# A change to a kernel

A Trainium2 kernel in Tile for eight cores. Each change is traced through the code before it is run; then its result is given, and at the end why.

## The reference

~~~python
import numpy as np
import jax
import jax.numpy as jnp
def _softmax(x, axis=-1):
    return jax.nn.softmax(x, axis=axis)
def _gelu(x):
    return jax.nn.gelu(x, approximate=True)
def _silu(x):
    return jax.nn.silu(x)
def _sigmoid(x):
    return jax.nn.sigmoid(x)
def _layernorm(x, axis=-1, eps=1e-05):
    m = jnp.mean(x, axis=axis, keepdims=True)
    v = jnp.var(x, axis=axis, keepdims=True)
    return (x - m) / jnp.sqrt(v + eps)
def _scatter_add(tgt, idx, src, axis=0):
    return tgt.at[idx].add(src)
def _segment_sum(src, seg, n):
    return jax.ops.segment_sum(src, seg, n)
kernel_name = 'mk_recurrent_d1_jaxref_r8_319757'
def setup_float32(seed: int=0):
    np.random.seed(seed)
    _w = jnp.asarray
    def _L0_attn_setup():
        import jax, jax.numpy as jnp
        import numpy as np
        D_MODEL = 128
        N_SCALES = 2
        R_MIN, R_MAX = (0.9, 0.999)
        TH_MIN, TH_MAX = (0.01, 1.0)
        B, S, D_IN = (4, 512, 128)
        D_PER = D_MODEL // N_SCALES
        def _scan_op(q_i, q_j):
            a_i, b_i = q_i
            a_j, b_j = q_j
            return (a_i * a_j, a_j * b_i + b_j)
        key = jax.random.key(0)
        ks = jax.random.split(key, 16)
        scale = 1.0 / np.sqrt(D_IN)
        inp = {'x': jax.random.normal(ks[0], (B, S, D_IN), jnp.float32)}
        k = 1
        for i in range(N_SCALES):
            inp[f'W_re{i}'] = jax.random.normal(ks[k], (D_IN, D_PER), jnp.float32) * scale
            k += 1
            inp[f'b_re{i}'] = jnp.zeros((D_PER,), jnp.float32)
            inp[f'W_im{i}'] = jax.random.normal(ks[k], (D_IN, D_PER), jnp.float32) * scale
            k += 1
            inp[f'b_im{i}'] = jnp.zeros((D_PER,), jnp.float32)
        inp['W_gate'] = jax.random.normal(ks[k], (D_MODEL, D_MODEL), jnp.float32) * (1.0 / np.sqrt(D_MODEL))
        inp['b_gate'] = jnp.zeros((D_MODEL,), jnp.float32)
        return inp
    _L0_attn_in = _L0_attn_setup()
    def _L0_ffn_setup():
        import jax, jax.numpy as jnp
        import numpy as np
        B, T, D = (1, 128, 128)
        E, S, H = (8, 2, 512)
        key = jax.random.key(0)
        kx, kg, k1, k2, k3 = jax.random.split(key, 5)
        X = jax.random.normal(kx, (B, T, D), jnp.float32)
        Wg = jax.random.normal(kg, (D, E), jnp.float32) * 0.02
        bg = jnp.zeros((E,), jnp.float32)
        W1 = jax.random.normal(k1, (E, D, H), jnp.float32) * 0.02
        W3 = jax.random.normal(k3, (E, D, H), jnp.float32) * 0.02
        W2 = jax.random.normal(k2, (E, H, D), jnp.float32) * 0.02
        return {'X': X, 'Wg': Wg, 'bg': bg, 'W1': W1, 'W2': W2, 'W3': W3}
    _L0_ffn_in = _L0_ffn_setup()
    _d = {'L0_attn_x': _L0_attn_in['x'], 'L0_attn_W_re0': _L0_attn_in['W_re0'], 'L0_attn_b_re0': _L0_attn_in['b_re0'], 'L0_attn_W_im0': _L0_attn_in['W_im0'], 'L0_attn_b_im0': _L0_attn_in['b_im0'], 'L0_attn_W_re1': _L0_attn_in['W_re1'], 'L0_attn_b_re1': _L0_attn_in['b_re1'], 'L0_attn_W_im1': _L0_attn_in['W_im1'], 'L0_attn_b_im1': _L0_attn_in['b_im1'], 'L0_attn_W_gate': _L0_attn_in['W_gate'], 'L0_attn_b_gate': _L0_attn_in['b_gate'], 'L0_ffn_Wg': _L0_ffn_in['Wg'], 'L0_ffn_bg': _L0_ffn_in['bg'], 'L0_ffn_W1': _L0_ffn_in['W1'], 'L0_ffn_W2': _L0_ffn_in['W2'], 'L0_ffn_W3': _L0_ffn_in['W3']}
    _x0 = _d['L0_attn_x']
    _d['L0_attn_x'] = jax.random.normal(jax.random.fold_in(jax.random.key(0), 1), (16, 256, 128), dtype=_x0.dtype)
    del _x0
    return _d
def reference_float32(L0_attn_x, L0_attn_W_re0, L0_attn_b_re0, L0_attn_W_im0, L0_attn_b_im0, L0_attn_W_re1, L0_attn_b_re1, L0_attn_W_im1, L0_attn_b_im1, L0_attn_W_gate, L0_attn_b_gate, L0_ffn_Wg, L0_ffn_bg, L0_ffn_W1, L0_ffn_W2, L0_ffn_W3):
    def _L0_attn_ref(x, W_re0, b_re0, W_im0, b_im0, W_re1, b_re1, W_im1, b_im1, W_gate, b_gate):
        import jax, jax.numpy as jnp
        import numpy as np
        D_MODEL = 128
        N_SCALES = 2
        R_MIN, R_MAX = (0.9, 0.999)
        TH_MIN, TH_MAX = (0.01, 1.0)
        B, S, D_IN = (4, 512, 128)
        D_PER = D_MODEL // N_SCALES
        def _scan_op(q_i, q_j):
            a_i, b_i = q_i
            a_j, b_j = q_j
            return (a_i * a_j, a_j * b_i + b_j)
        r_vals = np.linspace(R_MAX, R_MIN, N_SCALES)
        th_vals = np.linspace(TH_MIN, TH_MAX, N_SCALES)
        Ws = [(W_re0, b_re0, W_im0, b_im0), (W_re1, b_re1, W_im1, b_im1)]
        h_scales = []
        for i in range(N_SCALES):
            r = float(r_vals[i])
            theta = float(th_vals[i])
            a_c = np.complex64(r * np.exp(1j * theta))
            W_re, b_re, W_im, b_im = Ws[i]
            b = (x @ W_re + b_re + 1j * (x @ W_im + b_im)).astype(jnp.complex64) * (1.0 - r)
            a = jnp.full(b.shape, a_c, dtype=jnp.complex64)
            _, h = jax.lax.associative_scan(_scan_op, (a, b), axis=1)
            h_scales.append(h.real)
        h = jnp.concatenate(h_scales, axis=-1)
        gate = jax.nn.sigmoid(h @ W_gate + b_gate)
        return gate * h
    def _L0_ffn_ref(X, Wg, bg, W1, W2, W3):
        import jax, jax.numpy as jnp
        import numpy as np
        B, T, D = (1, 128, 128)
        E, S, H = (8, 2, 512)
        logits = jnp.einsum('btd,de->bte', X, Wg) + bg
        topv, topi = jax.lax.top_k(logits, S)
        w = jax.nn.softmax(topv, axis=-1)
        xs = X[:, :, None, :] * w[..., None]
        out = X
        for e in range(E):
            h = jax.nn.silu(jnp.einsum('btsd,dh->btsh', xs, W1[e])) * jnp.einsum('btsd,dh->btsh', xs, W3[e])
            y = jnp.einsum('btsh,hd->btsd', h, W2[e])
            mask = (topi == e)[..., None]
            out = out + jnp.where(mask, y, 0.0).sum(axis=2)
        return out
    x = L0_attn_x
    xn = _layernorm(x, axis=-1)
    s = _L0_attn_ref(xn, L0_attn_W_re0, L0_attn_b_re0, L0_attn_W_im0, L0_attn_b_im0, L0_attn_W_re1, L0_attn_b_re1, L0_attn_W_im1, L0_attn_b_im1, L0_attn_W_gate, L0_attn_b_gate)
    g = _silu(_L0_ffn_ref(xn, L0_ffn_Wg, L0_ffn_bg, L0_ffn_W1, L0_ffn_W2, L0_ffn_W3))
    x = x + s * g
    return x
_drawn_inputs = setup_float32
def setup_float32(seed=0):
    import zlib
    import numpy as np
    out = dict(_drawn_inputs(seed))
    spreads = {'L0_attn_b_re0': (0.0, 0.8),
     'L0_attn_b_im0': (0.0, 0.8),
     'L0_attn_b_re1': (0.0, 0.8),
     'L0_attn_b_im1': (0.0, 0.8),
     'L0_attn_b_gate': (0.0, 0.8),
     'L0_ffn_bg': (0.0, 0.8)}
    factors = {'L0_attn_W_re0': 8.0,
     'L0_attn_W_im0': 8.0,
     'L0_attn_W_gate': 8.0,
     'L0_ffn_Wg': 8.0,
     'L0_ffn_W1': 8.0,
     'L0_ffn_W2': 8.0,
     'L0_ffn_W3': 8.0}
    for name, (base, spread) in spreads.items():
        noise = np.random.default_rng([zlib.crc32(name.encode()), seed]).standard_normal(out[name].shape)
        drawn = base * np.exp(spread * noise) if base else spread * noise
        out[name] = jnp.asarray(drawn.astype(out[name].dtype))
    for name, factor in factors.items():
        out[name] = (out[name] * factor).astype(out[name].dtype)
    return out
def setup_inputs():
    return {k: jnp.asarray(v).astype(jnp.bfloat16) for k, v in setup_float32(0).items()}
def reference(**inputs):
    out = reference_float32(**{k: v.astype(jnp.float32) for k, v in inputs.items()})
    return jax.tree.map(lambda v: v.astype(jnp.bfloat16), out)
~~~

## The kernel

This version passes the check below.

~~~python
import ml_dtypes
import numpy as np
from concourse import bass, dve_ops, mybir
from concourse.libnrt import (
    PhysicalAddress,
    get_dma_mask_from_physical,
    logical_to_physical_core_id,
)
AF = mybir.ActivationFunctionType
OP = mybir.AluOpType
AX = mybir.AxisListType
BF = mybir.dt.bfloat16
F16 = mybir.dt.float16
F32 = mybir.dt.float32
I32 = mybir.dt.int32
U16 = mybir.dt.uint16
ET = mybir.EngineType
E, D, H = 8, 128, 512
CAP = 256
PADC = 264
BIG = 3.38e38
RND16 = 1.5 * 2.0 ** 27
R_SC = (0.999, 0.9)
TH_SC = (0.01, 1.0)
GRP = ((0, 2), (2, 4), (4, 6), (6, 8))
def input_shard_spec():
    return {"L0_attn_x": (("core_a", "core_b", "hbm"), None, None)}
def _scan_consts():
    p = np.arange(128)
    out = np.zeros((128, 4, 3, 128))
    for s in range(2):
        r, th = R_SC[s], TH_SC[s]
        for i, d in enumerate((-1, 0, 1)):
            k = 2 * (p[None, :] - p[:, None]) + d
            mag = np.where(k >= 0, 0.5 * (1 - r) * r ** np.maximum(k, 0), 0.0)
            out[:, 2 * s, i] = mag * np.cos(th * k)
            out[:, 2 * s + 1, i] = -mag * np.sin(th * k)
    return out.reshape(128, -1).astype(ml_dtypes.bfloat16)
def kernel(tc, ins, outs):
    nc = tc.nc
    out = outs[0]
    P = "L0_attn_"
    x = ins[P + "x"]
    tt_d = nc.inline_tensor(_scan_consts(), name="k_scan")
    pe, act, dve, pool, sp = nc.tensor, nc.scalar, nc.vector, nc.gpsimd, nc.sync
    with (
        tc.sbuf_pool(name="sb", bufs=1) as sb,
        tc.sbuf_pool(name="wk", bufs=5) as wk,
        tc.psum_pool(name="psa", bufs=2) as psA,
        tc.psum_pool(name="psb", bufs=3) as psB,
        tc.psum_pool(name="psy", bufs=1) as psY,
        tc.psum_pool(name="psx", bufs=1) as psX,
    ):
        x_sb = sb.tile([128, 4, 128], BF, name="x_sb")
        recv = [sb.tile([128, 8, 256], BF, name=f"recv{h}") for h in range(2)]
        ctx = tc.manual_schedule(engines={ET.PE, ET.Activation, ET.DVE, ET.Pool})
        ctx.__enter__()
        zero = sb.tile([128, 512], BF, name="zero")
        dve.memset(zero[:], 0.0)
        dif_i = sb.tile([128, 128], I32, name="dif_i")
        pool.iota(dif_i[:], [[1, 128]], base=0, channel_multiplier=-1)
        tie = sb.tile([128, 4, E], I32, name="tie")
        pool.iota(tie[:], [[0, 4], [-1, E]], base=7, channel_multiplier=0)
        e2_i = sb.tile([128, 4, E], I32, name="e2_i")
        pool.iota(e2_i[:], [[0, 4], [2, E]], base=0, channel_multiplier=0)
        eb_i = sb.tile([128, 16], I32, name="eb_i")
        pool.iota(eb_i[:], [[0, 2], [256, E]], base=0, channel_multiplier=0)
        val_i = sb.tile([128, 8], I32, name="val_i")
        pool.iota(val_i[:], [[256, 2], [0, 2], [128, 2]], base=0, channel_multiplier=1)
        it_i = sb.tile([128, 128], I32, name="it_i")
        pool.iota(it_i[:], [[0, 8], [1, 16]], base=0, channel_multiplier=0)
        col_i = sb.tile([128, 128], I32, name="col_i")
        pool.iota(col_i[:], [[16, 128]], base=0, channel_multiplier=0)
        blk_i = sb.tile([128, 8], I32, name="blk_i")
        pool.iota(blk_i[:], [[-16, 8]], base=0, channel_multiplier=1)
        eye = sb.tile([128, 128], BF, name="eye")
        dve.tensor_scalar(eye[:], dif_i[:], 0.0, None, OP.is_equal)
        cen = sb.tile([128, 128], BF, name="cen")
        dve.tensor_scalar(cen[:], dif_i[:], 0.0, 1.0 / 128, OP.is_equal, OP.subtract)
        low = sb.tile([128, 128], BF, name="low")
        dve.tensor_scalar(low[:], dif_i[:], 0.0, None, OP.is_gt)
        one = sb.tile([128, 128], BF, name="one")
        dve.memset(one[:], 1.0)
        eb = sb.tile([128, 4 * E], BF, name="eb")
        dve.tensor_copy(eb[:], e2_i[:].rearrange("p a b -> p (a b)"))
        m75 = sb.tile([128, 4 * E], BF, name="m75")
        dve.memset(m75[:], -7.5 / 128)
        val = sb.tile([128, 8], F32, name="val")
        dve.tensor_copy(val[:], val_i[:])
        it16 = sb.tile([128, 128], F16, name="it16")
        dve.tensor_scalar(it16[:], it_i[:], 7.5, None, OP.subtract)
        col16 = sb.tile([128, 128], F16, name="col16")
        dve.tensor_copy(col16[:], col_i[:])
        eye, cen, low, one = eye[:], cen[:], low[:], one[:]
        it16, col16 = it16[:], col16[:]
        with tc.collective(
            replica_groups=[list(range(8))], shared_outs=[r[:] for r in recv], sems=2
        ) as cc:
            sp.dma_start(
                out=x_sb[:].rearrange("p (b c) d -> p b (c d)", c=2),
                in_=x.rearrange("b (p c) d -> p b (c d)", c=2),
            )
            act.preload_act_table_set("sqrt_and_others")
            wg = sb.tile([128, E], BF, name="wg")
            act.dma_start(out=wg[:], in_=ins["L0_ffn_Wg"][:, :])
            bg = sb.tile([128, E], BF, name="bg")
            act.dma_start(out=bg[:], in_=ins["L0_ffn_bg"][:].partition_broadcast(128))
            wb = sb.tile([128, 4, 64], BF, name="wb")
            bb = sb.tile([128, 4, 64], BF, name="bb")
            pool.memset(bb[:], 0.0)
            names = ("re0", "im0", "re1", "im1")
            for i, nm in enumerate(names):
                pool.dma_start(out=wb[:, i, :], in_=ins[P + "W_" + nm][:, :])
            w1 = sb.tile([128, E, H], BF, name="w1")
            w3 = sb.tile([128, E, H], BF, name="w3")
            w2 = sb.tile([128, E, 4, D], BF, name="w2")
            W1, W3 = (ins["L0_ffn_" + k].rearrange("e d h -> d e h") for k in ("W1", "W3"))
            W2 = ins["L0_ffn_W2"].rearrange("e (p j) d -> p e j d", j=4)
            tt = sb.tile([128, 4, 384], BF, name="tt")
            wgate = sb.tile([128, 128], BF, name="wgate")
            bgate = sb.tile([128, 128], BF, name="bgate")
            pool.memset(bgate[:], 0.0)
            def load_w(lo, hi):
                sl = slice(lo, hi)
                sp.dma_start(out=w1[:, sl], in_=W1[:, sl])
                sp.dma_start(out=w3[:, sl], in_=W3[:, sl])
                sp.dma_start(out=w2[:, sl], in_=W2[:, sl])
            load_w(0, 1)
            load_w(1, 2)
            load_w(2, 4)
            for i, nm in enumerate(names):
                sp.dma_start(out=bb[0:1, i, :], in_=ins[P + "b_" + nm][:].unsqueeze(0))
            load_w(4, 6)
            load_w(6, 8)
            sp.dma_start(out=tt[:].rearrange("p a b -> p (a b)"), in_=tt_d[:, :])
            sp.dma_start(out=wgate[:], in_=ins[P + "W_gate"][:, :])
            sp.dma_start(out=bgate[0:1], in_=ins[P + "b_gate"][:].unsqueeze(0))
            rpe = [pe.shape_register(i) for i in range(16)]
            ract = [[act.shape_register(2 * i + k) for k in range(2)] for i in range(16)]
            rdve = [[dve.shape_register(2 * i + k) for k in range(2)] for i in range(16)]
            kpe = [pe.to_reg(1)]
            kact = [act.to_reg(v) for v in (1, 2, CAP, PADC)]
            kdve = [dve.to_reg(v) for v in (1, 2, CAP, PADC)]
            why = "counts of at most 256 tokens and their prefix sums, by construction"
            def load(row, eng, mx, mn):
                return nc.values_load_multi_w_load_instructions(
                    row[0:1, :], engines=(eng,), min_val=mn, max_val=mx,
                    skip_runtime_bounds_check_because=why)[1]
            def shapes(eng, regs, k, cnt, lo_, hi_):
                for i in range(lo_, hi_, 2):
                    eng.move_shape(regs[i] + regs[i + 1],
                                   [[(k[0], cnt[j]), (s, k[1]), (k[0], k[0]), (k[0], k[0])]
                                    for j in (i, i + 1) for s in k[2:]])
            eps = sb.tile([128, 1], F32, name="eps")
            dve.memset(eps[:], 1e-5)
            idx = [sb.tile([128, 4, 34], U16, name=f"idx{b}") for b in range(2)]
            idy = [sb.tile([128, 34], U16, name=f"idy{b}") for b in range(2)]
            yall = [sb.tile([128, 768], BF, name=f"yall{b}") for b in range(2)]
            y_ps = [psY.tile([128, 512], F32, name=f"y_ps{k}") for k in range(2)]
            def warm(n_):
                for k in range(n_):
                    pe.matmul(y_ps[k % 2][:], zero[:, 0:128], zero[:])
            warm(4)
            rst = sb.tile([128, 2, E], F32, name="rst")
            pool.memset(rst[:], 1.0)
            pool.memset(rst[:, :, 0:1], 0.0)
            for b in range(2):
                pool.memset(idx[b][:, :, 32:34], 0)
                pool.memset(idy[b][:, 32:34], 0)
            pool.memset(yall[0][:], 0.0)
            ps_xt = psB.tile([128, 512], BF, name="ps_xt", tag="B")
            for c in range(4):
                pe.transpose(ps_xt[:, c * 128:(c + 1) * 128], x_sb[:, c, :], eye)
            ps_wg = psB.tile([128, E], F32, name="ps_wg", tag="B")
            pe.matmul(ps_wg[:], cen, wg[:])
            xt = sb.tile([128, 512], BF, name="xt")
            warm(2)
            for i in range(2):
                act.copy(xt[:, i * 256:(i + 1) * 256], ps_xt[:, i * 256:(i + 1) * 256])
            st = sb.tile([128, 4, 6], F32, name="st")
            mv = sb.tile([128, 4, 2], F32, name="mv")
            wghl = sb.tile([128, 2, E], BF, name="wghl")
            for c in range(3):
                dve.bn_stats(st[:, c, :], x_sb[:, c, :])
            dve.tensor_copy(wghl[:, 0, :], ps_wg[:])
            dve.bn_stats(st[:, 3, :], x_sb[:, 3, :])
            dve.tensor_tensor(wghl[:, 1, :], ps_wg[:], wghl[:, 0, :], OP.subtract)
            for c in range(4):
                dve.bn_aggr(mv[:, c, :], st[:, c, :])
            ps_l = psB.tile([128, 4, E], F32, name="ps_l", tag="B")
            for c in range(4):
                for k in range(2):
                    pe.matmul(ps_l[:, c, :], xt[:, c * 128:(c + 1) * 128], wghl[:, k, :],
                              start=(k == 0), stop=(k == 1))
            sd = sb.tile([128, 4, 1], F32, name="sd")
            act.activation(sd[:], mv[:, :, 1:2], AF.Sqrt, bias=eps[:])
            act.preload_act_table_set("silu_and_others")
            rstd = sb.tile([128, 4, 1], F32, name="rstd")
            dve.reciprocal(rstd[:], sd[:])
            nmr = sb.tile([128, 2], F32, name="nmr")
            xn = sb.tile([128, 4, 128], BF, name="xn")
            for c in range(2):
                pool.tensor_scalar(xn[:, c, :], x_sb[:, c, :], mv[:, c, 0:1], rstd[:, c, :],
                                   OP.subtract, OP.mult)
            l0 = sb.tile([128, 4, E], F32, name="l0")
            dve.tensor_tensor(l0[:], ps_l[:], rstd[:].to_broadcast([128, 4, E]), OP.mult)
            dve.scalar_tensor_tensor(nmr[:], mv[:, 2:4, 0], -1.0, rstd[:, 2:4, 0], OP.mult, OP.mult)
            for c in range(2, 4):
                act.activation(xn[:, c, :], x_sb[:, c, :], AF.Identity, bias=nmr[:, c - 2:c - 1],
                               scale=rstd[:, c, :])
            l1 = sb.tile([128, 4, E], F32, name="l1")
            dve.tensor_tensor(l1[:], l0[:], bg[:].unsqueeze(1).to_broadcast([128, 4, E]), OP.add)
            lg = sb.tile([128, 4, E], F32, name="lg")
            dve.scalar_tensor_tensor(lg[:].bitcast(I32), l1[:].bitcast(I32), -8, tie[:],
                                     OP.bitwise_and, OP.bitwise_or)
            m8 = sb.tile([128, 4, 8], F32, name="m8")
            for c in range(4):
                dve.max(m8[:, c, :], lg[:, c, :])
            mk = sb.tile([128, 4, E], BF, name="mk")
            dve.tensor_tensor(mk[:], lg[:], m8[:, :, 1:2].to_broadcast([128, 4, E]), OP.is_ge)
            ps_r = psB.tile([128, 4, E], F32, name="ps_r", tag="B")
            warm(5)
            pe.matmul(ps_r[:].rearrange("p c e -> p (c e)"), one, eb[:], start=True, stop=False)
            pe.matmul(ps_r[:].rearrange("p c e -> p (c e)"), one, m75[:], start=False, stop=False)
            pe.matmul(ps_r[:].rearrange("p c e -> p (c e)"), low,
                      mk[:].rearrange("p c e -> p (c e)"), start=False, stop=False)
            mk4 = mk[:].rearrange("p (b c) e -> p b c e", c=2)
            pe.matmul(ps_r[:].rearrange("p (b c) e -> p b c e", c=2)[:, :, 1, :], one,
                      mk4[:, :, 0, :], start=False, stop=True)
            ps_c = psB.tile([128, 2, E], F32, name="ps_c", tag="B")
            for c in range(2):
                pe.matmul(ps_c[:], one, mk4[:, :, c, :], start=(c == 0), stop=(c == 1))
            warm(1)
            dm = sb.tile([128, 4], F32, name="dm")
            dve.tensor_tensor(dm[:], m8[:, :, 0], m8[:, :, 1], OP.subtract)
            th = sb.tile([128, 4], F32, name="th")
            act.activation(th[:], dm[:], AF.Tanh, scale=0.5)
            oh = sb.tile([128, 2, 4, E], BF, name="oh")
            dve.tensor_tensor(
                oh[:], lg[:].unsqueeze(1).to_broadcast([128, 2, 4, E]),
                m8[:, :, 0:2].rearrange("p q k -> p k q").unsqueeze(3).to_broadcast([128, 2, 4, E]),
                OP.is_equal)
            pr = sb.tile([128, 2, 4, E], F32, name="pr")
            dve.tensor_tensor(pr[:], oh[:], ps_r[:].unsqueeze(1).to_broadcast([128, 2, 4, E]), OP.mult)
            nrow = sb.tile([1, 16], U16, name="nrow")
            dve.tensor_scalar(nrow[:], ps_c[0:1].rearrange("p b e -> p (b e)"), 1.0, None, OP.max)
            pos = sb.tile([128, 8], F32, name="pos")
            dve.tensor_reduce(pos[:], pr[:].rearrange("p k q e -> p (k q) e"), AX.X, OP.add)
            wt = sb.tile([128, 2, 4], F32, name="wt")
            dve.tensor_scalar(wt[:, 0, :], th[:], 0.5, 0.5, OP.mult, OP.add)
            hi = sb.tile([128, 8], F32, name="hi")
            dve.tensor_scalar(hi[:], pos[:], RND16, RND16, OP.add, OP.subtract)
            dve.tensor_scalar(wt[:, 1, :], th[:], -0.5, 0.5, OP.mult, OP.add)
            lo = sb.tile([128, 8], F32, name="lo")
            dve.tensor_tensor(lo[:], pos[:], hi[:], OP.subtract)
            av = sb.tile([128, 8, 128], F16, name="av")
            ob = sb.tile([128, 8, 128], F16, name="ob")
            obc = sb.tile([128, 2, 2, 32], F16, name="obc")
            xw = sb.tile([128, 2, 4, 128], BF, name="xw")
            xwt = [sb.tile([128, 512], BF, name=f"xwt{b}") for b in range(2)]
            xs = [[sb.tile([128, 516], BF, name=f"xs{b}{g}") for g in range(4)] for b in range(2)]
            def weigh(b, eng, c, k):
                q = 2 * b + c
                if eng is act:
                    act.activation(xw[:, k, q, :], xn[:, q, :], AF.Copy, scale=wt[:, k, q:q + 1])
                else:
                    eng.tensor_scalar(xw[:, k, q, :], xn[:, q, :], wt[:, k, q:q + 1], None, OP.mult)
            def weigh_t(b, pool_=psX, tag="X"):
                ps = pool_.tile([128, 2, 2, 128], BF, name="ps_xw", tag=tag)
                for c in range(2):
                    for k in range(2):
                        pe.transpose(ps[:, k, c, :], xw[:, k, 2 * b + c, :], eye)
                return ps
            KC = ((0, 0), (0, 1), (1, 0), (1, 1))
            def kq(b, k, c):
                return k * 4 + 2 * b + c
            def put(b, lo_, hi_, ps):
                dve.tensor_copy(idx[b][:, lo_:hi_, 0:32], ps[:].rearrange("p (g w) -> p g w", w=32))
            def index_a(b, sel_=KC):
                for k, c in sel_:
                    q = kq(b, k, c)
                    dve.tensor_scalar(av[:, q, :], it16, lo[:, q:q + 1], None, OP.is_equal)
            def index_b(b, lo_, hi_, sel_=KC):
                cs_ = slice(lo_ * 32, hi_ * 32)
                for k, c in sel_:
                    q = kq(b, k, c)
                    dve.tensor_scalar(ob[:, q, cs_], col16[:, cs_], hi[:, q:q + 1], val[:, q:q + 1],
                                      OP.is_equal, OP.mult)
            def index_m(b, lo_, hi_):
                ps = psX.tile([128, (hi_ - lo_) * 32], F32, name="ps_i", tag="X")
                cs_ = slice(lo_ * 32, hi_ * 32)
                for n_, (k, c) in enumerate(KC):
                    q = kq(b, k, c)
                    pe.matmul(ps[:], av[:, q, :], ob[:, q, cs_], start=(n_ == 0), stop=(n_ == 3))
                return ps
            def gather(b, lo_, hi_):
                for g in range(lo_, hi_):
                    pool.indirect_copy(xs[b][g][:], xwt[b][:], idx[b][:, g, 0:33], True)
            obq = obc[:].rearrange("p k c w -> p (k c) w")
            q0 = lambda t: t[:].rearrange("p (k b c) -> p k b c", k=2, b=2)[:, :, 0, :]
            dve.tensor_tensor(obc[:], col16[:, 0:32].unsqueeze(1).unsqueeze(1).to_broadcast([128, 2, 2, 32]),
                              q0(hi).unsqueeze(3).to_broadcast([128, 2, 2, 32]), OP.is_equal)
            weigh(0, pool, 0, 1)
            weigh(0, act, 0, 0)
            weigh(0, act, 1, 0)
            weigh(0, act, 1, 1)
            weigh(1, pool, 0, 0)
            weigh(1, pool, 0, 1)
            index_a(0)
            dve.tensor_tensor(obc[:], obc[:], q0(val).unsqueeze(3).to_broadcast([128, 2, 2, 32]), OP.mult)
            ndve = load(nrow, ET.DVE, CAP, 1)
            shapes(dve, rdve, kdve, ndve, 0, 2)
            ps_xn = psB.tile([128, 512], BF, name="ps_xn", tag="B")
            for c in range(4):
                pe.transpose(ps_xn[:, c * 128:(c + 1) * 128], xn[:, c, :], eye)
            xnt = sb.tile([128, 512], BF, name="xnt")
            warm(1)
            ps_xw0 = weigh_t(0, psA, "A")
            xv = lambda b, k: xwt[b][:].rearrange("p (k c) -> p k c", k=2)[:, k, :]
            act.copy(xv(0, 0), ps_xw0[:, 0].rearrange("p c w -> p (c w)"))
            ps_i0 = psB.tile([128, 32], F32, name="ps_i", tag="B")
            for n_, (k, c) in enumerate(KC):
                pe.matmul(ps_i0[:], av[:, kq(0, k, c), :], obq[:, n_, :], start=(n_ == 0), stop=(n_ == 3))
            put(0, 0, 1, ps_i0)
            dve.tensor_copy(xv(0, 1), ps_xw0[:, 1].rearrange("p c w -> p (c w)"))
            gather(0, 0, 1)
            act.copy(xnt[:], ps_xn[:])
            npe = load(nrow, ET.PE, CAP, 1)
            for i in range(0, 16, 4):
                pe.move_shape(rpe[i:i + 4], [[(kpe[0], npe[j])] + [(kpe[0], kpe[0])] * 3 for j in range(i, i + 4)])
            nact = load(nrow, ET.Activation, CAP, 1)
            shapes(act, ract, kact, nact, 0, 4)
            index_b(0, 1, 4)
            bt = sb.tile([128, 4, 256], BF, name="bt")
            ps_bt = {}
            def bt_mm(i, pool_, tag):
                ps_b = ps_bt[i] = pool_.tile([128, 2, 256], F32, name="ps_b", tag=tag)
                for cc_ in range(2):
                    c = 2 * i + cc_
                    pe.matmul(ps_b[:, cc_, :], xnt[:, c * 128:(c + 1) * 128],
                              wb[:].rearrange("p a b -> p (a b)"), start=True, stop=False)
                    pe.matmul(ps_b[:, cc_, :], one, bb[:].rearrange("p a b -> p (a b)"),
                              start=False, stop=True)
            def bt_cp(i):
                act.copy(bt[:, 2 * i:2 * i + 2], ps_bt[i][:])
            h2 = sb.tile([128, 2, 256], BF, name="h2")
            ps_h = {}
            def conv(b, s):
                if b == 0 and s == 0:
                    ps_h[0] = psX.tile([128, 2, 256], F32, name="ps_h", tag="X")
                o = ps_h[0][s * 64:(s + 1) * 64, b, :]
                n_ = 0
                for ri in range(2):
                    k = 2 * s + ri
                    for c in range(2):
                        pe.matmul(o, bt[:, 2 * b + c, k * 64:(k + 1) * 64],
                                  tt[:, k, (1 - c) * 128:(1 - c) * 128 + 256],
                                  start=(n_ == 0), stop=(n_ == 3))
                        n_ += 1
            def conv2():
                act.copy(h2[:], ps_h[0][:])
            hbg = sb.tile([128, 128], BF, name="hbg")
            tg = sb.tile([128, 2, 256], BF, name="tg")
            s_g = sb.tile([128, 2, 2, 128], BF, name="s_g")
            ps_g = {}
            def gate():
                ps_g[0] = psX.tile([128, 4, 128], F32, name="ps_g", tag="X")
                for q in range(4):
                    pe.matmul(ps_g[0][:, q, :], h2[:, q // 2, (q % 2) * 128:(q % 2 + 1) * 128], wgate[:],
                              start=True, stop=False)
                    pe.matmul(ps_g[0][:, q, :], one, hbg[:], start=False, stop=True)
            def gate_a():
                act.activation(tg[:].rearrange("p b w -> p (b w)"), ps_g[0][:].rearrange("p q d -> p (q d)"), AF.Tanh)
            ps_s = {}
            def gate_t():
                ps_s[0] = psX.tile([128, 512], BF, name="ps_t", tag="X")
                for q in range(4):
                    pe.transpose(ps_s[0][:, q * 128:(q + 1) * 128],
                                 h2[:, q // 2, (q % 2) * 128:(q % 2 + 1) * 128], eye)
            def gate_s():
                dve.scalar_tensor_tensor(s_g[:].rearrange("p b c d -> p (b c d)"),
                                         tg[:].rearrange("p b w -> p (b w)"), 1.0, ps_s[0][:], OP.add, OP.mult)
            dif = sb.tile([128, 2, 2, E], F32, name="dif")
            dsel = sb.tile([128, 2, 4, E], F32, name="dsel")
            dps = sb.tile([128, 8], F32, name="dps")
            cps = sb.tile([128, 8], F32, name="cps")
            cbk = sb.tile([128, 8, 8], F16, name="cbk")
            blk_f = sb.tile([128, 8], I32, name="blk_f")
            blk = sb.tile([128, 8], F32, name="blk")
            sel_i = sb.tile([128, 128], I32, name="sel_i")
            sel = sb.tile([128, 128], F16, name="sel")
            def compact(step):
                if step == -2:
                    dve.tensor_scalar(hbg[:], bgate[:], 0.5, None, OP.mult)
                    dve.tensor_scalar(blk_f[:], blk_i[:], 4, None, OP.arith_shift_right)
                    dve.tensor_scalar(sel_i[:], dif_i[:], 15, None, OP.bitwise_and)
                elif step == -1:
                    dve.tensor_scalar(blk[:], blk_f[:], 0.0, None, OP.is_equal)
                    dve.tensor_scalar(sel[:], sel_i[:], 0.0, None, OP.is_equal)
                elif step == 0:
                    be = lambda t: t.rearrange("p (b o e) -> p b o e", b=2, o=1).to_broadcast([128, 2, 2, E])
                    dve.tensor_tensor(dif[:], be(off[:]), be(eb_i[:]), OP.subtract)
                elif step == 1:
                    dve.tensor_tensor(dsel[:], oh[:],
                                      dif[:].rearrange("p b c e -> p (b c) e").unsqueeze(1).to_broadcast([128, 2, 4, E]),
                                      OP.mult)
                elif step == 2:
                    dve.tensor_reduce(dps[:], dsel[:].rearrange("p k q e -> p (k q) e"), AX.X, OP.add)
                elif step == 3:
                    dve.scalar_tensor_tensor(cps[:], dps[:], 7.5, pos[:], OP.add, OP.add)
                elif step == 4:
                    dve.tensor_tensor(cbk[:], cps[:].unsqueeze(2).to_broadcast([128, 8, 8]),
                                      blk[:].unsqueeze(1).to_broadcast([128, 8, 8]), OP.mult)
                elif step == 5:
                    ps_j = ps_s["j"] = psX.tile([128, 2, 2, 16], F32, name="ps_j", tag="X")
                    pe.matmul(ps_j[:].rearrange("p k b c -> p (k b c)"), sel[:],
                              cbk[:].rearrange("p q w -> p (q w)"))
                else:
                    ps_j = ps_s["j"]
                    for b in range(2):
                        dve.tensor_copy(idy[b][:, 0:32].rearrange("p (k c) -> p k c", k=2), ps_j[:, :, b, :])
            inc = sb.tile([128, 16], F32, name="inc")
            off = sb.tile([128, 16], F32, name="off")
            orow = sb.tile([1, 16], U16, name="orow")
            def offsets():
                dve.tensor_tensor_scan(inc[:], rst[:].rearrange("p b e -> p (b e)"),
                                       ps_c[:].rearrange("p b e -> p (b e)"), 0.0, OP.mult, OP.add)
                dve.tensor_tensor(off[:], inc[:], ps_c[:].rearrange("p b e -> p (b e)"), OP.subtract)
                dve.tensor_copy(orow[:], off[0:1, :])
            units = [(b, e) for b in range(2) for e in range(E)]
            hid = {}
            def up(i, jp):
                b, e = units[i]
                g = e // 2
                xe = xs[b][g][:, (e - GRP[g][0]) * CAP:(e - GRP[g][0] + 1) * CAP].shape_from_register(rpe[i])
                pa = psA.tile([128, 2, CAP], F32, name="pa", tag="A")
                pb = psB.tile([128, 2, CAP], F32, name="pb", tag="B")
                for w, pt in ((w1, pa), (w3, pb)):
                    we = w[:, e, :].rearrange("d (p j) -> d j p", j=4)
                    for jj in range(2):
                        pe.matmul(pt[:, jj, :].shape_from_register(rpe[i]), we[:, 2 * jp + jj, :], xe)
                sa = wk.tile([128, 2, PADC], BF, name="sa")
                act.activation(sa[:, :, 0:CAP].shape_from_register(ract[i][1]),
                               pa[:].shape_from_register(ract[i][0]), AF.Silu)
                hd = wk.tile([128, 2, PADC], BF, name="hd")
                dve.custom_op(dve_ops.TENSOR_MUL_SAT,
                              out=hd[:, :, 0:CAP].shape_from_register(rdve[i][1]),
                              in0=pb[:].shape_from_register(rdve[i][0]),
                              in1=sa[:, :, 0:CAP].shape_from_register(rdve[i][1]),
                              s0=BIG, s1=-BIG)
                hid[i, jp] = hd
            def down(i, jp):
                b, e = units[i]
                hd = hid.pop((i, jp))
                yp = y_ps[i % 2][:, 0:CAP]
                for jj in range(2):
                    j = 2 * jp + jj
                    pe.matmul(yp.shape_from_register(rpe[i]), w2[:, e, j, :],
                              hd[:, jj, 0:CAP].shape_from_register(rpe[i]),
                              start=(j == 0), stop=(j == 3))
                if jp == 1:
                    act.copy(yall[b][:, bass.ds(oact[i], CAP)], yp)
            ygs, accs, sgs = {}, {}, {}
            def fin_gather(h):
                yg = ygs[h] = sb.tile([128, 516], BF, name=f"yg{h}")
                pool.indirect_copy(yg[:], yall[h][:, 0:512], idy[h][:, 0:33], True)
            def fin_acc(h):
                yg = ygs[h]
                acc = accs[h] = psB.tile([128, 2, 128], F32, name="acc", tag="B")
                pe.matmul(acc[:], eye, xn[:, 2 * h:2 * h + 2, :], start=True, stop=False)
                for c in range(2):
                    for k in range(2):
                        o = k * 256 + c * 128
                        pe.matmul(acc[:, c, :], yg[:, o:o + 128], eye, start=False, stop=(c + k == 2))
            def fin_silu(h):
                g = sgs[h] = wk.tile([128, 2, 128], BF, name="g")
                act.activation(g[:], accs[h][:], AF.Silu)
            def fin_send(h):
                g = sgs[h]
                sg = wk.tile([128, 2, 128], BF, name="sg")
                dve.tensor_tensor(sg[:], g[:], s_g[:, h], OP.mult)
                mine = sb.tile([128, 256], BF, name=f"mine{h}")
                dve.tensor_tensor(mine[:].rearrange("p (c d) -> p c d", c=2), sg[:],
                                  x_sb[:, 2 * h:2 * h + 2, :], OP.add)
                rows = out[:, :, :].rearrange("(r h) (p c) d -> h p r (c d)", h=2, c=2)[h]
                for arm in tc.SwitchCoreId([ET.Pool, ET.SP], n=256):
                    me = arm.logical % 8
                    base = arm.logical - me
                    ph = int(arm) % 128
                    if me == 0:
                        tot = 0
                        for r in range(1, 8):
                            src = logical_to_physical_core_id(base + r, arm.node_id_4, trn_type="TRN2")
                            tot += bin(get_dma_mask_from_physical(src, ph)).count("1")
                        cc.wait_entry_barrier(synchronizes=[recv[h][:]])
                        cc.wait_inc(cc.sems[h], tot, acquire=[recv[h][:]])
                        sp.dma_start(out=rows[:, 0, :], in_=mine[:])
                        sp.dma_start(out=rows[:, 1:, :], in_=recv[h][:, 1:, :])
                    else:
                        dst = logical_to_physical_core_id(base, arm.node_id_4, trn_type="TRN2")
                        pa = PhysicalAddress.from_phys(dst, node_id=arm.node_id_4)
                        cc.remote_dma(recv[h][:, me, :], mine[:], remote_sem=cc.sems[h],
                                      pid=pa.pnc, routing_id=pa.rid,
                                      dma_engine_mask=get_dma_mask_from_physical(ph, dst))
            tmp = {}
            def sh(eng, i):
                shapes(*((act, ract, kact, nact) if eng is act else (dve, rdve, kdve, ndve)), i, i + 2)
            def xw1_t():
                tmp["xw1"] = weigh_t(1)
            def xw1_cp():
                act.copy(xwt[1][:], tmp["xw1"][:].rearrange("p k c w -> p (k c w)"))
            def idx_m():
                tmp["i1"] = index_m(1, 0, 4)
            def idx_put():
                put(1, 0, 4, tmp["i1"])
                gather(1, 0, 4)
            plan = {
                0: lambda: (bt_cp(0), weigh(1, dve, 1, 0), sh(dve, 2)),
                1: lambda: (weigh(1, dve, 1, 1), index_a(1, KC[:1])),
                2: lambda: index_a(1, KC[1:]),
                3: lambda: (xw1_t(), index_b(1, 0, 4, KC[:2]), sh(act, 4), sh(dve, 4)),
                4: lambda: (xw1_cp(), index_b(1, 0, 4, KC[2:])),
                5: lambda: (sh(act, 6), sh(dve, 6)),
                6: lambda: idx_m(),
                7: lambda: (idx_put(), sh(act, 8), sh(dve, 8)),
                8: lambda: compact(-2),
                9: lambda: (bt_mm(1, psX, "X"), compact(-1), sh(act, 10), sh(dve, 10)),
                10: lambda: (bt_cp(1), compact(0)),
                11: lambda: (compact(1), sh(act, 12), sh(dve, 12)),
                12: lambda: compact(2),
                13: lambda: (compact(3), sh(act, 14), sh(dve, 14)),
                14: lambda: compact(4),
                15: lambda: compact(5),
                16: lambda: compact(6),
                17: lambda: conv(0, 0),
                18: lambda: conv(0, 1),
                19: lambda: (conv(1, 0), fin_gather(0)),
                20: lambda: conv(1, 1),
                21: lambda: conv2(),
                23: lambda: gate(),
                24: lambda: gate_a(),
                25: lambda: (gate_t(), fin_acc(0)),
                26: lambda: (gate_s(), fin_silu(0)),
                27: lambda: fin_send(0),
            }
            bt_mm(0, psB, "B")
            tmp["i0"] = index_m(0, 1, 4)
            put(0, 1, 4, tmp["i0"])
            offsets()
            gather(0, 1, 4)
            halves = [(i, jp) for i in range(len(units)) for jp in range(2)]
            LAG = 3
            for t in range(len(halves) + LAG):
                if t < len(halves):
                    i, jp = halves[t]
                    up(i, jp)
                    plan.get(t, lambda: None)()
                if t == 2:
                    oact = load(orow, ET.Activation, 512, 0)
                if t >= LAG:
                    down(*halves[t - LAG])
            fin_gather(1)
            fin_acc(1)
            fin_silu(1)
            fin_send(1)
            ctx.__exit__(None, None, None)
~~~

## The check

Each version is built for the chip and then run in the instruction-level simulator with its race detector on. The run must end, and the outputs must be finite and agree with the reference within bounds. A version can fail by a data race, a semaphore race, a deadlock, NaN or inf, wrong values, a read of memory that it has not written, or a refusal by the build. The simulator fills memory that was never written with NaN and refuses most reads of bytes that still belong to an earlier tile. Tile gives a tile its slot at its first write; tiles of one tag take their slots in the order in which the code first writes them, while other ready work may be reordered; a deadlock over slots is found when the kernel is built.

## Change 1, to the kernel above

~~~diff
--- before.py
+++ after.py
@@ -85,12 +85,22 @@
         dve.tensor_copy(eb[:], e2_i[:].rearrange("p a b -> p (a b)"))
         m75 = sb.tile([128, 4 * E], BF, name="m75")
         dve.memset(m75[:], -7.5 / 128)
+        eb75 = sb.tile([128, 16], F32, name="eb75")
+        dve.tensor_scalar(eb75[:], eb_i[:], 7.5, None, OP.subtract)
         val = sb.tile([128, 8], F32, name="val")
         dve.tensor_copy(val[:], val_i[:])
         it16 = sb.tile([128, 128], F16, name="it16")
         dve.tensor_scalar(it16[:], it_i[:], 7.5, None, OP.subtract)
         col16 = sb.tile([128, 128], F16, name="col16")
         dve.tensor_copy(col16[:], col_i[:])
+        blk_f = sb.tile([128, 8], I32, name="blk_f")
+        dve.tensor_scalar(blk_f[:], blk_i[:], 4, None, OP.arith_shift_right)
+        sel_i = sb.tile([128, 128], I32, name="sel_i")
+        dve.tensor_scalar(sel_i[:], dif_i[:], 15, None, OP.bitwise_and)
+        blk = sb.tile([128, 8], F32, name="blk")
+        dve.tensor_scalar(blk[:], blk_f[:], 0.0, None, OP.is_equal)
+        sel = sb.tile([128, 128], F16, name="sel")
+        dve.tensor_scalar(sel[:], sel_i[:], 0.0, None, OP.is_equal)
         eye, cen, low, one = eye[:], cen[:], low[:], one[:]
         it16, col16 = it16[:], col16[:]
         with tc.collective(
@@ -324,12 +334,14 @@
             put(0, 0, 1, ps_i0)
             dve.tensor_copy(xv(0, 1), ps_xw0[:, 1].rearrange("p c w -> p (c w)"))
             gather(0, 0, 1)
-            act.copy(xnt[:], ps_xn[:])
+            weigh(1, act, 1, 0)
+            weigh(1, act, 1, 1)
             npe = load(nrow, ET.PE, CAP, 1)
             for i in range(0, 16, 4):
                 pe.move_shape(rpe[i:i + 4], [[(kpe[0], npe[j])] + [(kpe[0], kpe[0])] * 3 for j in range(i, i + 4)])
             nact = load(nrow, ET.Activation, CAP, 1)
             shapes(act, ract, kact, nact, 0, 4)
+            act.copy(xnt[:], ps_xn[:])
             index_b(0, 1, 4)
             bt = sb.tile([128, 4, 256], BF, name="bt")
             ps_bt = {}
@@ -385,31 +397,25 @@
             dps = sb.tile([128, 8], F32, name="dps")
             cps = sb.tile([128, 8], F32, name="cps")
             cbk = sb.tile([128, 8, 8], F16, name="cbk")
-            blk_f = sb.tile([128, 8], I32, name="blk_f")
-            blk = sb.tile([128, 8], F32, name="blk")
-            sel_i = sb.tile([128, 128], I32, name="sel_i")
-            sel = sb.tile([128, 128], F16, name="sel")
             def compact(step):
-                if step == -2:
+                if step == -1:
                     dve.tensor_scalar(hbg[:], bgate[:], 0.5, None, OP.mult)
-                    dve.tensor_scalar(blk_f[:], blk_i[:], 4, None, OP.arith_shift_right)
-                    dve.tensor_scalar(sel_i[:], dif_i[:], 15, None, OP.bitwise_and)
-                elif step == -1:
-                    dve.tensor_scalar(blk[:], blk_f[:], 0.0, None, OP.is_equal)
-                    dve.tensor_scalar(sel[:], sel_i[:], 0.0, None, OP.is_equal)
                 elif step == 0:
                     be = lambda t: t.rearrange("p (b o e) -> p b o e", b=2, o=1).to_broadcast([128, 2, 2, E])
-                    dve.tensor_tensor(dif[:], be(off[:]), be(eb_i[:]), OP.subtract)
+                    pool.tensor_tensor(dif[:], be(off[:]), be(eb75[:]), OP.subtract)
                 elif step == 1:
-                    dve.tensor_tensor(dsel[:], oh[:],
+                    pool.tensor_tensor(dsel[:], oh[:],
                                       dif[:].rearrange("p b c e -> p (b c) e").unsqueeze(1).to_broadcast([128, 2, 4, E]),
                                       OP.mult)
                 elif step == 2:
-                    dve.tensor_reduce(dps[:], dsel[:].rearrange("p k q e -> p (k q) e"), AX.X, OP.add)
+                    d3 = dsel[:].rearrange("p k q e -> p (k q) e")
+                    for w_ in (4, 2):
+                        pool.tensor_tensor(d3[:, :, 0:w_], d3[:, :, 0:w_], d3[:, :, w_:2 * w_], OP.add)
+                    pool.tensor_tensor(dps[:].unsqueeze(2), d3[:, :, 0:1], d3[:, :, 1:2], OP.add)
                 elif step == 3:
-                    dve.scalar_tensor_tensor(cps[:], dps[:], 7.5, pos[:], OP.add, OP.add)
+                    pool.tensor_tensor(cps[:], dps[:], pos[:], OP.add)
                 elif step == 4:
-                    dve.tensor_tensor(cbk[:], cps[:].unsqueeze(2).to_broadcast([128, 8, 8]),
+                    pool.tensor_tensor(cbk[:], cps[:].unsqueeze(2).to_broadcast([128, 8, 8]),
                                       blk[:].unsqueeze(1).to_broadcast([128, 8, 8]), OP.mult)
                 elif step == 5:
                     ps_j = ps_s["j"] = psX.tile([128, 2, 2, 16], F32, name="ps_j", tag="X")
@@ -506,45 +512,61 @@
             def sh(eng, i):
                 shapes(*((act, ract, kact, nact) if eng is act else (dve, rdve, kdve, ndve)), i, i + 2)
             def xw1_t():
-                tmp["xw1"] = weigh_t(1)
+                tmp["xw1"] = weigh_t(1, psB, "B")
             def xw1_cp():
                 act.copy(xwt[1][:], tmp["xw1"][:].rearrange("p k c w -> p (k c w)"))
             def idx_m():
                 tmp["i1"] = index_m(1, 0, 4)
             def idx_put():
                 put(1, 0, 4, tmp["i1"])
-                gather(1, 0, 4)
-            plan = {
-                0: lambda: (bt_cp(0), weigh(1, dve, 1, 0), sh(dve, 2)),
-                1: lambda: (weigh(1, dve, 1, 1), index_a(1, KC[:1])),
-                2: lambda: index_a(1, KC[1:]),
-                3: lambda: (xw1_t(), index_b(1, 0, 4, KC[:2]), sh(act, 4), sh(dve, 4)),
-                4: lambda: (xw1_cp(), index_b(1, 0, 4, KC[2:])),
-                5: lambda: (sh(act, 6), sh(dve, 6)),
-                6: lambda: idx_m(),
-                7: lambda: (idx_put(), sh(act, 8), sh(dve, 8)),
-                8: lambda: compact(-2),
-                9: lambda: (bt_mm(1, psX, "X"), compact(-1), sh(act, 10), sh(dve, 10)),
-                10: lambda: (bt_cp(1), compact(0)),
-                11: lambda: (compact(1), sh(act, 12), sh(dve, 12)),
-                12: lambda: compact(2),
-                13: lambda: (compact(3), sh(act, 14), sh(dve, 14)),
-                14: lambda: compact(4),
-                15: lambda: compact(5),
-                16: lambda: compact(6),
-                17: lambda: conv(0, 0),
-                18: lambda: conv(0, 1),
-                19: lambda: (conv(1, 0), fin_gather(0)),
-                20: lambda: conv(1, 1),
-                21: lambda: conv2(),
-                23: lambda: gate(),
-                24: lambda: gate_a(),
-                25: lambda: (gate_t(), fin_acc(0)),
-                26: lambda: (gate_s(), fin_silu(0)),
-                27: lambda: fin_send(0),
+                gather(1, 0, 1)
+                for st_ in range(5):
+                    compact(st_)
+                gather(1, 1, 4)
+            pre = {
+                1: lambda: (xw1_cp(), sh(dve, 2)),
+                2: lambda: sh(act, 4),
+                3: lambda: sh(dve, 4),
+                4: lambda: (sh(act, 6), compact(-1)),
+                5: lambda: sh(dve, 6),
+                6: lambda: (idx_put(), sh(act, 8)),
+                7: lambda: sh(dve, 8),
+                8: lambda: (bt_cp(0), sh(dve, 10)),
+                9: lambda: sh(act, 10),
+                10: lambda: (bt_cp(1), sh(dve, 12)),
+                11: lambda: sh(act, 12),
+                12: lambda: sh(dve, 14),
+                13: lambda: sh(act, 14),
+                15: lambda: compact(6),
+                20: lambda: conv2(),
+                22: lambda: gate_a(),
+                24: lambda: gate_s(),
+                25: lambda: fin_silu(0),
+                26: lambda: fin_send(0),
             }
-            bt_mm(0, psB, "B")
+            post = {
+                0: lambda: index_a(1, KC[2:3]),
+                1: lambda: index_a(1, KC[3:]),
+                2: lambda: index_b(1, 0, 4, KC[:1]),
+                3: lambda: index_b(1, 0, 4, KC[1:2]),
+                4: lambda: index_b(1, 0, 4, KC[2:]),
+                5: lambda: idx_m(),
+                7: lambda: bt_mm(0, psX, "X"),
+                9: lambda: bt_mm(1, psX, "X"),
+                13: lambda: compact(5),
+                16: lambda: conv(0, 0),
+                17: lambda: conv(0, 1),
+                18: lambda: conv(1, 0),
+                19: lambda: (conv(1, 1), fin_gather(0)),
+                21: lambda: gate(),
+                23: lambda: gate_t(),
+                24: lambda: fin_acc(0),
+            }
+            warm(2)
+            xw1_t()
+            warm(1)
             tmp["i0"] = index_m(0, 1, 4)
+            index_a(1, KC[:2])
             put(0, 1, 4, tmp["i0"])
             offsets()
             gather(0, 1, 4)
@@ -553,8 +575,9 @@
             for t in range(len(halves) + LAG):
                 if t < len(halves):
                     i, jp = halves[t]
+                    pre.get(t, lambda: None)()
                     up(i, jp)
-                    plan.get(t, lambda: None)()
+                    post.get(t, lambda: None)()
                 if t == 2:
                     oact = load(orow, ET.Activation, 512, 0)
                 if t >= LAG:
~~~

### Trace

1. The diff, in order.
- Preamble: new `eb75` (F32, [128,16]). `blk_f`, `sel_i`, `blk` and `sel` move up from `compact(-2)` and `compact(-1)`, all on DVE.
- After `gather(0, 0, 1)`: two ACT `weigh(1, act, 1, k)` calls replace the DVE ones of plan 0 and 1. The `xnt` copy moves behind the `nact` load and shapes.
- `compact`: step -1 keeps only `hbg`. Steps 0 to 4 move from DVE to Pool, the 7.5 moves into `eb75`, and the reduce becomes three adds.
- `xw1_t` uses psB tag "B" instead of psX.
- `idx_put` splits the gather and runs compact steps 0 to 4 on Pool.
- `plan` becomes `pre` (before `up`) and `post` (after it). `bt_mm(0)` moves from psB to psX at post 7.
- Before the loop: `warm(2)`, `xw1_t()`, `warm(1)`, and an early `index_a(1, KC[:2])`.

2. Preamble sources. `eb75` reads `eb_i`, `blk_f` reads `blk_i` and `sel_i` reads `dif_i`. Each is written by a Pool `iota` above the new lines. `blk_f` and `sel_i` are written before `blk` and `sel` read them. The later duplicate `sb.tile` calls are deleted, so `compact` closes over the new names. The rebinding `eye, cen, low, one = ...` does not touch `blk` or `sel`, so `blk[:]` and `sel[:]` remain tile views. SBUF growth is 64 bytes per partition.

3. Are the Pool operands legal? The Trainium skill bars GpSimd from PSUM. Step 0 reads `off` and `eb75`; step 1 `oh` and `dif`; step 2 `dsel`; step 3 `dps` and `pos`; step 4 `cps` and `blk`. All are `sb` tiles; `ps_c` and `ps_r` are read only by DVE in this chain. The patterns have at most three free dims: [2,2,8], [2,4,8], [8,4], [8,8]. Each core works on its own 16 partitions, and no step reads another partition.

4. Is the arithmetic unchanged? `pos` is 256e + rank - 7.5, since `one` times `eb` gives 128·2e and `m75` gives -7.5. `dif` is now off - (256e - 7.5) = off - 256e + 7.5. The one-hot sum picks that entry, and `cps` = off + rank, as before. The tree adds columns 0:4 and 4:8, then 0:2 and 2:4, then 0 and 1, covering all eight. In the in-place adds, output and in0 are the same addresses, while in1 lies in disjoint columns. All values are small multiples of one half, exact in fp32; `cbk` holds integers below 512, exact in F16.

5. Tag "B", three slots. First writes in order: `ps_xt`, `ps_wg`, `ps_l`, `ps_r`, `ps_c`, `ps_xn`, `ps_i0`, then the new `ps_xw`, then `pb` of (0,0). When `ps_xw` is first written, `ps_c` is still live: `offsets()` is written later, behind `put(0, 1, 4, tmp["i0"])`, which waits for an `index_m` that sits after `xw1_t` on PE. If `ps_xw` needed `ps_c`'s slot, PE and DVE would wait in a ring. Does it? Slots come from a free pool. `ps_i0` is freed by `put(0, 0, 1, ps_i0)`, already written on DVE. `ps_xn` is freed by `act.copy(xnt[:], ps_xn[:])`, also written earlier. The replaced `bt_mm(0, psB, "B")` was likewise the eighth B tile, ahead of `offsets()`, so strict rotation would have closed the same ring in the version known to pass.

6. Can those frees be delayed by later PE work? DVE's `put(0,0,1)` waits for the `ps_i0` matmuls, which precede `xw1_t`. ACT reaches the `xnt` copy through two `weigh`s (needing `xn` and `wt`), the `nact` load (needing `nrow` from DVE) and shapes. None of these waits on a later PE instruction. `pb(0,0)` takes the other freed slot; `pb(0,1)` can take `ps_c`'s after `offsets()` or `ps_xw`'s after `xw1_cp`, which pre 1 puts before `up(0,1)`. No ring forms.

7. `xw1_t` inputs. It reads `xw[:, k, 2]` and `xw[:, k, 3]`. The first pair comes from `weigh(1, pool, 0, 0)` and `weigh(1, pool, 0, 1)`, the second from the two new ACT calls, whose arguments are b=1, c=1, k=0 and 1. All four are written earlier. `xwt[1]` is filled at pre 1 and first gathered at pre 6.

8. Index of batch 1. `av` q=2 and q=3 are written by `index_a(1, KC[:2])` before the loop, q=6 at post 0 and q=7 at post 1. `ob` for q=2, 3 and then 6 with 7 is written at post 2, 3 and 4. `idx_m` at post 5 reads all four. `put` at pre 6 fills `idx[1]` for every group, so both gathers follow it. `xs[1][0]` is first needed at t=16.

9. Tag "X", one slot, with the release of each tile:
- `index_m(0)`: `put` before the loop.
- `idx_m`, post 5: put at pre 6.
- `bt_mm(0)`, post 7: `bt_cp(0)` at pre 8.
- `bt_mm(1)`, post 9: pre 10.
- `ps_j`, post 13: `compact(6)` at pre 15.
- `ps_h`, post 16 to 19: `conv2` at pre 20.
- `ps_g`, post 21: pre 22.
- `ps_t`, post 23: pre 24.

Each release is written before the next tile's first write. Banks are psA 2, psB 3, psY 2, psX 1, eight in all.

10. Shape registers. `up` at t uses i = t // 2. DVE starts with 0 and 1; i=2 is needed at t=4 and set at pre 1; 4 by t=8 at pre 3; 6 by t=12 at pre 5; 8 by t=16 at pre 7; then 10, 12, 14 at pre 8, 10, 12 against 20, 24, 28. ACT starts with 0 to 3; 4 at pre 2, 6 at pre 4, 8 at pre 6, 10, 12, 14 at pre 9, 11, 13. None is late, and none is missing.

11. Pool order and the tail. At pre 6 Pool runs a gather, compact 0 to 4, then three gathers; `off` was written before the loop. `compact(5)` at post 13 reads `cbk` and `sel`; `compact(6)` at pre 15 fills `idy`. `fin_gather(0)` at post 19 follows `down` of half 15, written at t=18, so `yall[0]` is complete. `fin_acc(0)` at post 24, `fin_silu(0)` at pre 25 and `fin_send(0)` at pre 26 keep their order, with `s_g` made at pre 24. `acc` holds one B slot only until pre 25, leaving two for `pb`. `hbg` is made at pre 4 and read at post 21.

12. Ring through ACT? `fin_silu(0)` at pre 25 waits for PE `fin_acc`, which waits for Pool's gather, which waits for ACT copies up to half 15. All of those precede it on ACT.

13. The riskiest access is `ps_xw` taking a B slot while `ps_c` is live; it closes on `put(0, 0, 1, ps_i0)`, written earlier and independent of `xw1_t`. No producer is missing, values are equal, and no slot ring stands. The residual risk is a builder rule on the new Pool operands. The forecast is a pass.

Verdict before the run: it passes the check (chance of passing: 88 in 100).

### Result

The version passed the check.

## Why change 1 passed

A near version gave wrong values:

~~~text
AssertionError: relative error 4.247846e-02 > 2e-2
assert 0.04247846100258012 < 0.02
~~~

From that version to this one (the hunks that bear on the fault; 3 others are left out):

~~~diff
--- before.py
+++ after.py
@@ -515,34 +520,50 @@
             def idx_put():
                 put(1, 0, 4, tmp["i1"])
-                gather(1, 0, 4)
-            plan = {
-                0: lambda: (xw1_cp(), index_a(1, KC[2:]), sh(dve, 2)),
-                1: lambda: (sh(act, 4), index_b(1, 0, 4, KC[:2])),
-                2: lambda: (index_b(1, 0, 4, KC[2:]), sh(dve, 4)),
-                3: lambda: idx_m(),
-                4: lambda: (idx_put(), sh(act, 6)),
+                gather(1, 0, 1)
+                for st_ in range(5):
+                    compact(st_)
+                gather(1, 1, 4)
+            pre = {
+                1: lambda: (xw1_cp(), sh(dve, 2)),
+                2: lambda: sh(act, 4),
+                3: lambda: sh(dve, 4),
+                4: lambda: (sh(act, 6), compact(-1)),
                 5: lambda: sh(dve, 6),
-                6: lambda: bt_mm(0, psX, "X"),
-                7: lambda: (bt_cp(0), sh(act, 8), sh(dve, 8)),
-                8: lambda: compact(-1),
-                9: lambda: (bt_mm(1, psX, "X"), compact(0), sh(act, 10), sh(dve, 10)),
-                10: lambda: (bt_cp(1), compact(1)),
-                11: lambda: (compact(2), sh(act, 12), sh(dve, 12)),
-                12: lambda: compact(3),
-                13: lambda: (compact(4), sh(act, 14), sh(dve, 14)),
-                14: lambda: compact(5),
+                6: lambda: (idx_put(), sh(act, 8)),
+                7: lambda: sh(dve, 8),
+                8: lambda: (bt_cp(0), sh(dve, 10)),
+                9: lambda: sh(act, 10),
+                10: lambda: (bt_cp(1), sh(dve, 12)),
+                11: lambda: sh(act, 12),
+                12: lambda: sh(dve, 14),
+                13: lambda: sh(act, 14),
                 15: lambda: compact(6),
+                20: lambda: conv2(),
+                22: lambda: gate_a(),
+                24: lambda: gate_s(),
+                25: lambda: fin_silu(0),
+                26: lambda: fin_send(0),
+            }
+            post = {
+                0: lambda: index_a(1, KC[2:3]),
+                1: lambda: index_a(1, KC[3:]),
+                2: lambda: index_b(1, 0, 4, KC[:1]),
+                3: lambda: index_b(1, 0, 4, KC[1:2]),
+                4: lambda: index_b(1, 0, 4, KC[2:]),
+                5: lambda: idx_m(),
+                7: lambda: bt_mm(0, psX, "X"),
+                9: lambda: bt_mm(1, psX, "X"),
+                13: lambda: compact(5),
                 16: lambda: conv(0, 0),
                 17: lambda: conv(0, 1),
-                18: lambda: (conv(1, 0), fin_gather(0)),
-                19: lambda: conv(1, 1),
-                20: lambda: conv2(),
+                18: lambda: conv(1, 0),
+                19: lambda: (conv(1, 1), fin_gather(0)),
                 21: lambda: gate(),
-                22: lambda: (gate_a(), fin_acc(0)),
-                23: lambda: (gate_t(), fin_silu(0)),
-                24: lambda: gate_s(),
-                25: lambda: fin_send(0),
+                23: lambda: gate_t(),
+                24: lambda: fin_acc(0),
             }
+            warm(2)
             xw1_t()
+            warm(1)
             tmp["i0"] = index_m(0, 1, 4)
             index_a(1, KC[:2])
~~~

The easiest place to break is `fin_gather(0)`, which reads `yall[0][:, 0:512]`. That buffer is filled expert by expert in `down`, by `act.copy(yall[b][:, bass.ds(oact[i], CAP)], yp)` when `jp == 1`. With `LAG = 3`, the last copy for batch 0 belongs to half 15, which is (7, 1), and `down(*halves[t - LAG])` writes it at t = 18, after that trip's plan, or `post`, entry. The changed version has `19: lambda: (conv(1, 1), fin_gather(0))`, one trip later, so all eight copies precede the gather.

The near version has `18: lambda: (conv(1, 0), fin_gather(0))`. There the gather stands before expert 7's copy in the program. Tile orders the two as written: the gather reads first and the copy lands later. Nothing races and nothing is NaN, because `pool.memset(yall[0][:], 0.0)` and expert 6's copy, CAP columns wide, leave finite bytes there. Batch 0 tokens routed to expert 7 therefore took wrong contributions, which fits the relative error 4.247846e-02 against 2e-2. Tile takes the dependency from written order, so a reader written too early gets old data. The message names no tile.

The kernel before the change also gathers at 19. The rewritten Pool chain keeps off + rank, with `eb75` carrying the 7.5.

On a chip. No chip run of this version is shown, and a pass in the simulator leaves that open.

The trace in hindsight. The forecast was right. Step 11 decided it: it places `fin_gather(0)` at post 19 behind the `down` of half 15, written at t = 18, and that is the margin the near version lacks. Step 13 ranks the B slot of `ps_xw` as riskiest, while the run that failed did so at the gather. Recounted: the eighth B tile, q = 2, 3, 6, 7, the shape registers, eight PSUM banks and off + rank all hold. The pass settles the doubts about a slot ring in steps 5 and 6, and step 13's open point on builder rules for the new Pool operands, for the build and the simulator only.

To carry over. When a software-pipelined plan is re-timed, compute for each gather the trip in which the lagged stage writes its last input, and whether the plan entry runs before or after that stage within the trip.
